# A change to a kernel

A Trainium2 kernel in raw Bass for eight cores. Each change is traced through the code before it is run; then its result is given, and at the end why.

## The inputs

From the reference program:

~~~python
kernel_name = 'mk_prb_d1_jaxref_2048_7d9f79'
def setup_inputs(seed: int = 0):
    np.random.seed(seed)
    _w = jnp.asarray
    def _L0_attn_setup():
        import jax, jax.numpy as jnp
        import numpy as np
        C = 8.0
        B, S, D = (4, 4096, 2048)
        key = jax.random.key(seed)
        k1, k2, k3, k4 = jax.random.split(key, 4)
        x = jax.random.normal(k1, (B, S, D), dtype=jnp.float32)
        std = 1.0 / np.sqrt(D)
        Wa = jax.random.normal(k2, (D, D), dtype=jnp.float32) * std
        Wx = jax.random.normal(k3, (D, D), dtype=jnp.float32) * std
        ba = jnp.zeros((D,), dtype=jnp.float32)
        bx = jnp.zeros((D,), dtype=jnp.float32)
        u = jax.random.uniform(k4, (D,), minval=0.9, maxval=0.999, dtype=jnp.float32)
        Lam = -jnp.log(u ** (-1.0 / C) - 1.0)
        return {'x': x, 'Wa': Wa, 'Wx': Wx, 'ba': ba, 'bx': bx, 'Lam': Lam}
    _L0_attn_in = _L0_attn_setup()
    def _L0_ffn_setup():
        import jax, jax.numpy as jnp
        import numpy as np
        RANK = 64
        SCALING = 1.0 / RANK
        TEMPERATURE = 1.0
        key = jax.random.key(seed)
        k_x, k_a, k_b, k_w = jax.random.split(key, 4)
        B_, S, D = (4, 2048, 2048)
        E, R, O = (8, RANK, 2048)
        x = jax.random.normal(k_x, (B_, S, D), dtype=jnp.float32)
        A = jax.random.normal(k_a, (E, R, D), dtype=jnp.float32) * (1.0 / np.sqrt(D))
        Bw = jax.random.normal(k_b, (E, O, R), dtype=jnp.float32) * 0.02
        Wr = jax.random.normal(k_w, (E, D), dtype=jnp.float32) * (1.0 / np.sqrt(D))
        br = jnp.zeros((E,), dtype=jnp.float32)
        return {'x': x, 'A': A, 'B': Bw, 'Wr': Wr, 'br': br}
    _L0_ffn_in = _L0_ffn_setup()
    _d = {
        "L0_attn_x": _L0_attn_in["x"],
        "L0_attn_Wa": _L0_attn_in["Wa"],
        "L0_attn_Wx": _L0_attn_in["Wx"],
        "L0_attn_ba": _L0_attn_in["ba"],
        "L0_attn_bx": _L0_attn_in["bx"],
        "L0_attn_Lam": _L0_attn_in["Lam"],
        "L0_ffn_A": _L0_ffn_in["A"],
        "L0_ffn_B": _L0_ffn_in["B"],
        "L0_ffn_Wr": _L0_ffn_in["Wr"],
        "L0_ffn_br": _L0_ffn_in["br"],
    }
    _x0 = _d["L0_attn_x"]
    _d["L0_attn_x"] = jax.random.normal(jax.random.fold_in(jax.random.key(seed), 1), (8, 2048, 2048), dtype=_x0.dtype)
    del _x0
    return _d
~~~

## The kernel

This version passes the check below. Parts that the changes do not touch are left out, as marked.

~~~python
import numpy as np
from contextlib import ExitStack
import concourse.bass as bass
import concourse.mybir as mybir
from concourse.bass_utils import run_bass_kernel_spmd
F32 = mybir.dt.float32
BF16 = mybir.dt.bfloat16
F16 = mybir.dt.float16
AF = mybir.ActivationFunctionType
ALU = mybir.AluOpType
AX = mybir.AxisListType.X
S = 2048
D = 2048
ER = 512
EPS = 1e-5
XS = 128.0
NC = 2
NR = 5
LA = 4
# ... lines 20 to 27 left out
class Queue:
    def __init__(self, sem):
        self.sem = sem
        self.items = []
        self.met = {}
    def need(self, toks):
        for t in toks:
            if t is None:
                continue
            if isinstance(t, list):
                self.need(t)
                continue
            sem, v = t
            if self.met.get(id(sem), 0) < v:
                self.met[id(sem)] = v
                self.items.append(("wait", sem.h, v))
    def op(self, name, *args, after=(), inc=True, **kw):
        self.need(after)
        if inc:
            tok = self.sem.bump(1)
            self.items.append(("op", name, args, kw, self.sem.h, 1))
            return tok
        self.items.append(("op", name, args, kw, None, 0))
        return None
    def dma(self, out, in_, sem, after=()):
        self.need(after)
        tok = sem.bump(16)
        self.items.append(("dma", out, in_, sem.h))
        return tok
# ... lines 57 to 61 left out
            "stt": lambda: e.scalar_tensor_tensor,
            "scan": lambda: e.tensor_tensor_scan,
            "copy": lambda: e.tensor_copy, "memset": lambda: e.memset,
# ... lines 65 to 79 left out
def build_nc():
    nc = bass.Bass("TRN2", target_bir_lowering=False)
    def din(name, shape, dt=F32):
        return nc.dram_tensor(name, shape, dt, kind="ExternalInput").ap()
    xin = din("x", [S, D])
    xT = din("xT", [D, S])
    wu = din("wu", [16, 4, 128, 1024])
    apk = din("apk", [D, ER])
    btu = din("btu", [16, 128, 512])
    wr_d = din("wr", [128, 128])
    ba_d = din("ba_t", [128, 16])
    bx_d = din("bx_t", [128, 16])
    lam_d = din("lam_t", [128, 16])
    brb_d = din("brb", [128, 32])
    id_d = din("ident", [128, 128])
# ... lines 95 to 100 stand in the diff
        return Sem(top.enter_context(nc.semaphore(name)))
    def sb(name, shape, dt=F32):
        return top.enter_context(nc.sbuf_tensor(name, shape, dt))
    ident = sb("identf", [128, 128])
    ones = sb("onesf", [128, 128])
    selr = sb("selrf", [128, 8])
    brb = sb("brbf", [128, 32])
    ba = sb("ba_s", [128, 16])
    bx = sb("bx_s", [128, 16])
    lam = sb("lam_s", [128, 16])
    cng = sb("cng", [128, 16])
    epsb = sb("epsb", [128, 1])
    wrhl = sb("wrhl", [128, 512], BF16)
# ... lines 114 to 121 stand in the diff
    g_pr = sb("g_pr", [128, 32])
    g_pm = sb("g_pm", [128, 32])
    g_c1 = sb("g_c1", [128, 32])
    g_c2 = sb("g_c2", [128, 32])
    g_g = sb("g_g", [128, 32])
    g_mx = sb("g_mx", [128, 4])
    g_sm = sb("g_sm", [128, 4])
    g_rc = sb("g_rc", [128, 4])
    g_tm = sb("g_tm", [128, 4])
    xh = [sb(f"xh{j}", [128, 4096], F16) for j in range(7)]
    xl = [sb(f"xl{j}", [128, 4096], F16) for j in range(7)]
# ... lines 133 to 139 stand in the diff
    PE = Queue(newsem("q_pe"))
    ACT = Queue(newsem("q_act"))
    DVE = Queue(newsem("q_dve"))
    POOL = Queue(newsem("q_pool"))
    SP = Queue(newsem("q_sp"))
    def xc(j, kt, lo=False):
        t = xl[j] if lo else xh[j]
        return t[:, kt * 512:kt * 512 + 512]
    def ks(kt):
        return slice(kt * 128, kt * 128 + 128)
    def tcols(c, tb):
        return slice(c * 1024 + tb * 512, c * 1024 + tb * 512 + 512)
    def half(t, j):
        return t[:, j * 512:j * 512 + 512]
    s_cst = newsem("s_cst")
# ... lines 155 to 160 stand in the diff
    s_stg = [newsem(f"s_stg{j}") for j in range(2)]
    x_ok = [[None] * 8 for _ in range(7)]
    x_free = [None] * 7
    row_free = [[None] * 8 for _ in range(7)]
# ... lines 165 to 171 stand in the diff
    for t, d in ((ident, id_d), (ones, on_d), (selr, sel_d), (brb, brb_d),
                 (ba, ba_d), (bx, bx_d), (lam, lam_d)):
        cst = ACT.dma(t[:], d, s_cst)
    wrf = ch[17]
    wr_ld = ACT.dma(wrf[:, 0:128], wr_d, s_ch[17])
    eps_ok = DVE.op("memset", epsb[:], EPS)
    e1 = ACT.op("activation", cng[:], lam[:], AF.Exp, scale=-1.0, after=[cst])
# ... lines 179 to 181 left out
    def wr_view(o):
        return bass.AP(wrhl, o, [[512, 128], [32, 16], [1, 8]])
    wr_src = bass.AP(wrf, 0, [[512, 128], [8, 16], [1, 8]])
    wr1 = ACT.op("activation", wr_view(0), wr_src, AF.Copy, after=[wr_ld, z])
    wr_ok = DVE.op("tensor_tensor", wr_view(8), wr_src, wr_view(0),
                   ALU.subtract, after=[wr_ld, wr1])
# ... lines 188 to 197 stand in the diff
            w.append(st_hist.get("aggr"))
        t = DVE.op("bn_stats", st6[:, 6 * j:6 * j + 6], buf, after=w)
        if j == 3:
            st_hist["aggr"] = DVE.op("bn_aggr", mv[c][:, 2 * i:2 * i + 2],
# ... lines 202 to 346 stand in the diff
        elif kt < 8:
            mh, ml, xt_ok = tmp_view(kt, False), tmp_view(kt, True), tmp_ok[kt]
        else:
            mh, ml, xt_ok = xc(6, kt - 8), xc(6, kt - 8, True), x_ok[6][kt - 8]
        h_mov.append((kt, mh, ml))
        for e in range(4):
            for i, (w, m) in enumerate(((hi, mh), (hi, ml), (lo, mh))):
                p = PE.op("matmul", bank[HB[e]][:], w[:, ks(e)], m,
                          start=(n == 0 and i == 0), stop=(n == 15 and i == 2),
                          skip_group_check=True,
                          after=[a_ok[n], xt_ok,
                                 bank_free[HB[e]] if n == 0 else None],
                          inc=(i == 2 and (e == 3 or n == 15)))
# ... lines 360 to 365 stand in the diff
                    k, m0, m1 = h_mov[n - 3 + g]
                    r = PE.op("matmul", bank[RB][32 * g:32 * g + 32, :],
                              wrhl[:, k * 32:k * 32 + 32], m1 if i else m0,
                              start=(n == 3 and i == 0),
                              stop=(n == 15 and i == 1),
                              skip_group_check=True, tile_position=(0, 32 * g),
                              after=[wr1, wr_ok,
                                     bank_free[RB] if n == 3 else None],
                              inc=(i == 1 and g == 3))
# ... lines 375 to 388 left out
        bank_free[RB] = [lg]
# ... lines 390 to 405 left out
        bank_free[gb] = [t]
# ... lines 407 to 437 left out
    def gated(c, tb, e, buf, free, h_ok, p, gb):
        i = e % 2
        hf = buf["H"][e]
        t = DVE.op("tensor_tensor", hf, hf, bank[gb][:], ALU.mult,
                   after=[h_ok[e], p])
        bank_free[gb] = [t]
# ... lines 444 to 450 stand in the diff
                    after=[h, q])
        free["SG"][i] = [s]
        hg_ok[c, e, tb] = s
        return [h, q, s]
    UNITS = 16
    ITEMS = [(0, "P1"), (0, "P2")]
    for u in range(UNITS):
# ... lines 458 to 463 left out
        ITEMS += [(u, "H2")] if y else []
        if u + 1 < UNITS:
            ITEMS.append((u + 1, "P1"))
        ITEMS += [(u, "H3")] if y else []
        ITEMS += [(u, "P3"), (u, "P4")]
        if u + 1 < UNITS:
            ITEMS.append((u + 1, "P2"))
# ... lines 471 to 477 stand in the diff
    def gate_phase(c, background):
        slot_n[0] = 0
        roles = {0: {"A11": 4, "A12": 5, "A21": 0, "A22": 1, "S1": 2, "S2": 3}}
        for u in range(UNITS):
            p = roles[u]
            roles[u + 1] = {"A11": p["S1"], "A12": p["A11"], "A21": p["A21"],
                            "A22": p["S2"], "S1": p["A12"], "S2": p["A22"]}
        ld, made, idle, split_tok, slot, prod, post = {}, {}, {}, {}, {}, {}, {}
        hg_ld = {}
        def load(u, name, free):
            blk = ("A11", "A12", "A21", "A22").index(name)
            r = roles[u][name]
            ld[u, name] = SP.dma(wf[r][:], wu[u, blk], s_wf[r],
                                 after=[free, wf_free[r]])
            wf_free[r] = []
        def combine(q):
            if q >= NP:
                return
            u, name = ITEMS[q]
            r = roles[u]
            if name == "P6":
                t = DVE.op("tensor_tensor", wf[r["S1"]][:], wf[r["A21"]][:],
                           wf[r["A22"]][:], ALU.add,
                           after=[ld[u, "A21"], ld[u, "A22"],
                                  idle.get((u, "S1")), wf_free[r["S1"]]])
                made[u, "S1"] = t
                made[u, "S2"] = DVE.op("tensor_tensor", wf[r["S2"]][:],
                                       wf[r["S1"]][:], wf[r["A11"]][:],
                                       ALU.subtract,
                                       after=[t, ld[u, "A11"],
                                              idle.get((u, "S2")),
                                              wf_free[r["S2"]]])
                wf_free[r["S1"]] = wf_free[r["S2"]] = []
            if name == "P7":
                made[u, "S3"] = DVE.op("tensor_tensor", wf[r["A21"]][:],
                                       wf[r["A11"]][:], wf[r["A21"]][:],
                                       ALU.subtract, after=[made[u, "S1"]])
            if name == "P3":
                made[u, "S4"] = DVE.op("tensor_tensor", wf[r["A12"]][:],
                                       wf[r["A12"]][:], wf[r["S2"]][:],
                                       ALU.subtract,
                                       after=[made[u, "S2"], split_tok[u, "P2"]])
        def prep(q):
# ... lines 521 to 533 left out
            src, ok = {"P1": ("A11", "A11"), "P2": ("A12", "A12"),
                       "P6": ("S2", "S2"), "P5": ("S1", "S1"),
                       "P7": ("A21", "S3"), "P3": ("A12", "S4"),
                       "P4": ("A22", "A22")}[name]
            tok = ld[u, ok] if ok[0] == "A" else made[u, ok]
# ... lines 539 to 545 stand in the diff
            if n >= UNITS:
                if name == "P4":
                    for x in range(6):
                        wf_free[x] = [h, p, made[u, "S4"]] + split_tok[u, "P3"]
                return
            if name == "P5":
# ... lines 552 to 560 left out
        def product(q):
            u, name = ITEMS[q]
            s = slot[q]
            hi, lo = ring[s][:, 0:1024], ring[s][:, 1024:2048]
            if name[0] == "H":
                kb = int(name[1])
                for o in range(2):
# ... lines 568 to 570 left out
                    for tb in range(2):
                        b = YBK[2 * o + tb]
                        mh, ml = half(hi, tb), half(lo, tb)
                        for i, (wt, m) in enumerate(((bh, mh), (bh, ml), (bl, mh))):
                            p = PE.op("matmul", bank[b][:], wt, m,
                                      start=(kb == 0 and i == 0),
                                      stop=(kb == 3 and i == 2),
                                      skip_group_check=True,
# ... lines 579 to 673 left out
        def finish(hp, blk):
# ... lines 675 to 680 left out
            outs.append((hp, blk, o))
        def stores():
            for hp, blk, o in outs:
                ht = hp + 8 * (blk // 2)
                r = RTB[blk]
                ch_free[r] = [SP.dma(out[ks(ht), tcols(c, blk % 2)], ch[r][:],
# ... lines 687 to 703 stand in the diff
            hp, isx = u // 2, u % 2
            h1, h2 = hp, hp + 8
            if name == "P1":
                copy_out(u, "P1", S1B)
            elif name == "P6":
                copy_out(u, "P6", S2B)
            elif name == "P7":
                copy_out(u, "P7", S1B)
            if not isx:
                if name == "P2":
                    t = add_out(u, "P2", S1B, AB[0])
                    a_t[0] = sig(AB[0], ch[AB[0]][:], ba, h1, t)
                    if hp > 0:
                        scan(hp - 1, 2)
# ... lines 718 to 740 stand in the diff
                    a_t[2] = t
                    for blk, ht in ((0, h1), (3, h2), (1, h1), (2, h2)):
                        a_t[blk] = ACT.op("activation", ch[AB[blk]][:],
# ... lines 744 to 749 stand in the diff
                for blk in range(4):
                    s_t[blk] = ACT.op("activation", ch[SB[blk]][:],
                                      ch[AB[blk]][:], AF.Square,
                                      after=[a_t[blk], ch_free[SB[blk]]])
                    ch_free[SB[blk]] = []
                i_t[0] = i_add
            elif name == "P6":
                for blk in range(4):
# ... lines 758 to 761 left out
                    s_t[blk] = ACT.op("activation", ch[SB[blk]][:],
                                      ch[SB[blk]][:], AF.Sqrt, scale=-1.0,
                                      bias=1.0, after=[s_t[blk]])
# ... lines 765 to 799 left out
        done = [0]
        def step(q):
            combine(q + LA + 1)
            product(q)
            prep(q + LA)
            after_product(q)
            background(q)
            done[0] = q + 1
# ... lines 808 to 1033 stand in the diff
    for b in range(4):
# ... lines 1035 to 1040 stand in the diff
            SP.run(sync)
        @blk.tensor
        def _(tensor):
            PE.run(tensor)
        @blk.scalar
        def _(scalar):
            ACT.run(scalar)
        @blk.vector
        def _(vector):
            DVE.run(vector)
        @blk.gpsimd
        def _(gpsimd):
# ... lines 1053 to 1055 left out
def _prep_shared(inputs):
# ... lines 1057 to 1059 left out
    A = np.asarray(inputs["L0_ffn_A"], f32)
# ... lines 1061 to 1100 left out
~~~

## The check

Each version is built for the chip and then run in the instruction-level simulator with its race detector on. The run must end, and the outputs must be finite and agree with the reference within bounds. A version can fail by a data race, a semaphore race, a deadlock, NaN or inf, wrong values, a read of memory that it has not written, or a refusal by the build. The simulator fills memory that was never written with NaN and refuses most reads of bytes that still belong to an earlier tile.

## Change 1, to the kernel above

~~~diff
--- before.py
+++ after.py
@@ -95,6 +95,8 @@
     on_d = din("ones", [128, 128])
     sel_d = din("selr", [128, 8])
     out = nc.dram_tensor("out", [D, S], F32, kind="ExternalOutput").ap()
+    ad = nc.dram_tensor("ad", [16, 128, 1024], BF16, kind="Internal").ap()
+    xnd = nc.dram_tensor("xnd", [D, 1024], F32, kind="Internal").ap()
     hgd = nc.dram_tensor("hgd", [2, 4, 128, 2048], BF16, kind="Internal").ap()
     top = ExitStack()
     def newsem(name):
@@ -114,8 +116,10 @@
     car = sb("car", [128, 16])
     st6 = sb("st6", [128, 24])
     mv = [sb(f"mv{c}", [128, 16]) for c in range(NC)]
-    sd = sb("sd", [128, 4])
-    rs = sb("rs", [128, 4])
+    sd = sb("sd", [128, 8])
+    rs = sb("rs", [128, 8])
+    rsx = sb("rsx", [128, 8])
+    nbx = sb("nbx", [128, 8])
     g_lt = sb("g_lt", [128, 32])
     g_ls = sb("g_ls", [128, 32])
     g_ex = sb("g_ex", [128, 32])
@@ -133,7 +137,7 @@
     ring = [sb(f"ring{j}", [128, 2048], BF16) for j in range(NR)]
     btb = sb("btb", [128, 2048], BF16)
     wf = [sb(f"wf{j}", [128, 1024]) for j in range(6)]
-    ch = [sb(f"ch{j}", [128, 512]) for j in range(18)]
+    ch = [sb(f"ch{j}", [128, 512]) for j in range(19)]
     aux = [sb(f"aux{j}", [128, 512]) for j in range(2)]
     bank = [top.enter_context(nc.psum_tensor(f"pb{j}", [128, 512], F32))
             for j in range(8)]
@@ -155,6 +159,9 @@
     s_wf = [newsem(f"s_wf{j}") for j in range(6)]
     s_wh = [newsem(f"s_wh{j}") for j in range(12)]
     s_ch = [newsem(f"s_ch{j}") for j in range(18)]
+    s_ar = [newsem(f"s_ar{j}") for j in range(16)]
+    s_ad = [newsem(f"s_ad{j}") for j in range(16)]
+    s_nd = [newsem(f"s_nd{j}") for j in range(2)]
     s_out = [newsem(f"s_out{j}") for j in range(4)]
     s_rg = [newsem(f"s_rg{j}") for j in range(NR)]
     s_aux = [newsem(f"s_aux{j}") for j in range(2)]
@@ -165,7 +172,7 @@
     hg_ok = {}
     wf_free = [[] for _ in range(6)]
     ring_free = [[] for _ in range(NR)]
-    ch_free = [[] for _ in range(18)]
+    ch_free = [[] for _ in range(19)]
     aux_free = [[], []]
     bank_free = [[] for _ in range(8)]
     btb_free = []
@@ -188,10 +195,6 @@
     ch_free[17] = [wr_ok]
     sq0 = ACT.op("activation", sd[:, 0:1], epsb[:], AF.Sqrt, after=[eps_ok])
     st_hist = {}
-    def stat_load(c, i, j, buf, sem, free):
-        row = c * 1024 + i * 128
-        return SP.dma(buf, xin[row:row + 128, j * 512:j * 512 + 512], sem,
-                      after=[free])
     def stat_sum(c, i, j, buf, ld):
         w = [ld]
         if j == 0:
@@ -202,145 +205,186 @@
                                      st6[:], after=[t])
             st_hist[(c, i)] = st_hist["aggr"]
         return t
-    BM, BR = 0, 2
-    def bcast_tile(c, tb, i, dgm, dgr, free):
-        k = 8 * tb + 2 * i
-        t = ACT.op("activation", sd[:, i:i + 1], mv[c][:, k + 1:k + 2], AF.Sqrt,
-                   bias=epsb[:], after=[st_hist[(c, 4 * tb + i)], sq0,
-                                        st_hist.get("dg")])
-        m = DVE.op("tensor_scalar", dgm[:, ks(i)], ident[:], mv[c][:, k:k + 1],
-                   None, ALU.mult, after=[cst, free, st_hist[(c, 4 * tb + i)]])
-        r = DVE.op("reciprocal", rs[:, i:i + 1], sd[:, i:i + 1], after=[t])
-        r = DVE.op("tensor_scalar", dgr[:, ks(i)], ident[:], rs[:, i:i + 1], XS,
-                   ALU.mult, ALU.mult, after=[r])
-        if i == 3:
-            st_hist["dg"] = r
-        PE.op("matmul", bank[BM][:, ks(i)], ones[:], dgm[:, ks(i)], start=True,
-              stop=True, skip_group_check=True, after=[cst, m, bank_free[BM]],
-              inc=False)
-        return PE.op("matmul", bank[BR][:, ks(i)], ones[:], dgr[:, ks(i)],
-                     start=True, stop=True, skip_group_check=True,
-                     after=[r, bank_free[BR]])
-    def bcast_end(p):
-        m = DVE.op("copy", aux[0][:], bank[BM][:], after=[p, aux_free[0]])
-        r = ACT.op("activation", aux[1][:], bank[BR][:], AF.Copy,
-                   after=[p, aux_free[1]])
-        bank_free[BM], bank_free[BR] = [m], [r]
+    BCM, BCR = ch[7], ch[18]
+    def bcast_diag(c, tb, free):
+        w = [st_hist[(c, 4 * tb + 3)], st_hist.get("dg"), cst, free]
+        var = bass.AP(mv[c], 8 * tb + 1, [[16, 128], [2, 4]])
+        t = ACT.op("activation", sd[:, 0:4], var, AF.Sqrt, bias=epsb[:], after=w)
+        r = DVE.op("reciprocal", rs[:, 0:4], sd[:, 0:4], after=[t])
+        for i in range(4):
+            k = 8 * tb + 2 * i
+            DVE.op("tensor_scalar", BCM[:, ks(i)], ident[:], mv[c][:, k:k + 1],
+                   None, ALU.mult, after=w)
+            r = DVE.op("tensor_scalar", BCR[:, ks(i)], ident[:], rs[:, i:i + 1],
+                       XS, ALU.mult, ALU.mult, after=[r])
+        st_hist["dg"] = r
+        return r
+    def bcast(dg):
+        for b, d in ((4, BCM), (5, BCR)):
+            for i in range(4):
+                p = PE.op("matmul", bank[b][:, ks(i)], ones[:], d[:, ks(i)],
+                          start=True, stop=True, skip_group_check=True,
+                          after=[cst, dg, bank_free[b]], inc=(i == 3))
+        m = DVE.op("copy", BCM[:], bank[4][:], after=[p])
+        r = ACT.op("activation", BCR[:], bank[5][:], AF.Copy, after=[p])
+        bank_free[4], bank_free[5] = [m], [r]
         return [m, r]
     wh = [half(wf[j // 2], j % 2) for j in range(12)]
-    CX = (13, 14, 15, 16, 17)
-    XB = {j: wh[j] for j in range(8)}
-    XB.update({12 + j: ch[b][:] for j, b in enumerate(CX)})
-    xb_sem = {j: s_wh[j] for j in range(8)}
-    xb_sem.update({12 + j: s_ch[b] for j, b in enumerate(CX)})
-    POOLS = [list(range(8)), list(range(8)) + [12, 13, 14, 15, 16],
-             [12, 13, 14, 15, 16, 4, 5, 6, 7]]
-    xb_free = {j: [] for j in XB}
-    xb_idle = list(XB)
-    def xb_next(pool):
-        b = next(j for j in xb_idle if j in POOLS[pool])
-        xb_idle.remove(b)
+    XB = wh[:8]
+    xb_free = {j: [] for j in range(8)}
+    xb_idle = list(range(8))
+    def xb_next():
+        b = xb_idle.pop(0)
         return b, XB[b]
     def xb_give(b, toks):
         xb_free[b] = list(toks)
         xb_idle.append(b)
-    def split(src, ready, j, kt, extra=()):
-        w = [ready, x_free[j], row_free[j][kt], list(extra)]
+    def split(src, ready, j, kt):
+        w = [ready, x_free[j], row_free[j][kt]]
         t = ACT.op("activation", xc(j, kt), src, AF.Copy, after=w)
-        p = POOL.op("tensor_tensor", xc(j, kt, True), src, xc(j, kt),
-                    ALU.subtract, after=w + [t])
+        p = DVE.op("tensor_tensor", xc(j, kt, True), src, xc(j, kt),
+                   ALU.subtract, after=w + [t])
         x_ok[j][kt] = [t, p]
         return [t, p]
-    def x_load(pool, c, tb, kt):
-        b, v = xb_next(pool)
-        ld = SP.dma(v, xT[ks(kt), tcols(c, tb)], xb_sem[b], after=[xb_free[b]])
-        return b, v, ld
-    def x_norm(v, ld, bc):
-        t = DVE.op("tensor_tensor", v, v, aux[0][:], ALU.subtract, after=[ld, bc])
-        return DVE.op("tensor_tensor", v, v, aux[1][:], ALU.mult, after=[t])
-    x1_ld = {}
-    def x_first_load(c, n):
-        x1_ld[n] = x_load(0, c, 0, KORD[n])
-    def x_first(c, n, bc):
-        kt = KORD[n]
-        b, v, ld = x1_ld[n]
-        t = x_norm(v, ld, bc)
-        xb_give(b, split(v, t, 0 if kt < 8 else 4, kt % 8))
-        aux_free[0] = aux_free[1] = [t]
     TMP = (3, 4, 5, 6, 7, 8, 9, 10)
     tmp_ok = [None] * 8
     chx = [t[:].bitcast(F16) for t in ch]
     def tmp_view(kt, lo):
         return half(chx[TMP[kt]], 1 if lo else 0)
-    held = {}
-    x2_ld = {}
-    def x_second_load(c, kt):
-        pool = 1 if kt < 6 else 2
-        x2_ld[kt] = (x_load(pool, c, 1, kt), x_load(pool, c, 1, kt + 8))
-    def x_second(c, kt, bc):
-        pool = 1 if kt < 6 else 2
-        (b1, B12, l1), (b2, B22, l2) = x2_ld[kt]
-        n1 = x_norm(B12, l1, bc)
-        n2 = x_norm(B22, l2, bc)
-        aux_free[0] = aux_free[1] = [n2]
+    def combos(kt, B12, n1, B22, n2):
         w = [n1, ch_free[TMP[kt]]]
         t = ACT.op("activation", tmp_view(kt, False), B12, AF.Copy, after=w)
-        p12 = POOL.op("tensor_tensor", tmp_view(kt, True), B12,
-                      tmp_view(kt, False), ALU.subtract, after=w + [t])
-        tmp_ok[kt] = [t, p12]
+        d12 = DVE.op("tensor_tensor", tmp_view(kt, True), B12,
+                     tmp_view(kt, False), ALU.subtract, after=w + [t])
+        tmp_ok[kt] = [t, d12]
         s22 = split(B22, n2, 6, kt)
-        b3, T1 = xb_next(pool)
+        b3, T1 = xb_next()
         q = DVE.op("tensor_tensor", T1, B12, xc(0, kt), ALU.subtract,
                    after=[n1, xb_free[b3], x_ok[0][kt]])
         q = DVE.op("tensor_tensor", T1, T1, xc(0, kt, True), ALU.subtract, after=[q])
-        sT1 = split(T1, q, 5, kt)
-        b4, T3 = xb_next(pool)
+        b4, T3 = xb_next()
         q3 = DVE.op("tensor_tensor", T3, B22, B12, ALU.subtract,
                     after=[n1, n2, xb_free[b4]])
-        xb_give(b1, [t, p12, q3])
-        b5, T2 = xb_next(pool)
+        sT1 = split(T1, q, 5, kt)
+        b5, T2 = xb_next()
         q2 = DVE.op("tensor_tensor", T2, B22, T1, ALU.subtract,
                     after=[n2, q, xb_free[b5]])
-        b6, X3 = xb_next(pool)
+        xb_give(b4, split(T3, q3, 2, kt))
+        xb_give(b3, sT1 + [q2])
+        b6, X3 = xb_next()
         q4 = DVE.op("tensor_tensor", X3, xc(4, kt), T2, ALU.subtract,
                     after=[q2, xb_free[b6], x_ok[4][kt]])
         q5 = DVE.op("tensor_tensor", X3, X3, xc(4, kt, True), ALU.add, after=[q4])
+        xb_give(b5, split(T2, q2, 1, kt) + [q4])
         xb_give(b6, split(X3, q5, 3, kt))
-        xb_give(b2, s22 + [q2])
-        xb_give(b3, sT1 + [q2])
-        held[kt] = (b4, T3, q3, b5, T2, q2, q4)
-    def x_third(kt):
-        b4, T3, q3, b5, T2, q2, q4 = held[kt]
-        xb_give(b5, split(T2, q2, 1, kt, [a_done[2 * kt]]) + [q4])
-        xb_give(b4, split(T3, q3, 2, kt, [a_done[2 * kt + 1]]))
+        return [t, d12, q3], s22 + [q2, q3]
+    XN = {0: (2, 5), 1: (1, 3)}
+    land_free = [[] for _ in range(6)]
+    land = {}
+    xn_ok = {}
+    tr_done = {}
+    def xn_tile(tb, i, hf):
+        t = (xh if i < 2 else xl)[XN[tb][hf]]
+        return bass.AP(t, 0, [[4096, 128], [1, 4096]]).bitcast(F32).rearrange(
+            "p (k c) -> p k c", k=8)[:, :, (i % 2) * 128:(i % 2) * 128 + 128]
+    def land_load(p):
+        f = p % 6
+        row = (p // 2) * 128
+        land[p] = SP.dma(wf[f][:], xin[row:row + 128,
+                                       (p % 2) * 1024:(p % 2) * 1024 + 1024],
+                         s_wf[f], after=[land_free[f]])
+    def norm_tile(i):
+        for j in range(4):
+            p = 2 * i + j // 2
+            a = stat_sum(0, i, j, half(wf[p % 6], j % 2), land[p])
+        a = st_hist[(0, i)]
+        t = ACT.op("activation", sd[:, i:i + 1], mv[0][:, 2 * i + 1:2 * i + 2],
+                   AF.Sqrt, bias=epsb[:], after=[a, sq0])
+        r = DVE.op("reciprocal", rs[:, i:i + 1], sd[:, i:i + 1], after=[t])
+        r = DVE.op("tensor_scalar", rsx[:, i:i + 1], rs[:, i:i + 1], XS, None,
+                   ALU.mult, after=[r])
+        r = DVE.op("stt", nbx[:, i:i + 1], mv[0][:, 2 * i:2 * i + 1], -1.0,
+                   rsx[:, i:i + 1], ALU.mult, ALU.mult, after=[r])
+        for h in range(2):
+            p = 2 * i + h
+            t = ACT.op("activation", xn_tile(i // 4, i % 4, h),
+                       wf[p % 6][:].rearrange("p (k c) -> p k c", k=8),
+                       AF.Identity, scale=rsx[:, i:i + 1], bias=nbx[:, i:i + 1],
+                       after=[r])
+            land_free[p % 6] = [t]
+        xn_ok[i // 4, i % 4] = t
+    def transposed(tb, kt, b):
+        for i in range(4):
+            p = PE.op("matmul", bank[b][:, ks(i)],
+                      xn_tile(tb, i, kt // 8)[:, kt % 8, :], ident[:],
+                      start=True, stop=True, skip_group_check=True,
+                      after=[cst, xn_ok[tb, i], bank_free[b]], inc=(i == 3))
+        row_free[XN[tb][kt // 8]][kt % 8] = p
+        return p
+    def x_first0(n):
+        kt = KORD[n]
+        b = n % 3
+        p = transposed(0, kt, b)
+        bank_free[b] = split(bank[b][:], p, 0 if kt < 8 else 4, kt % 8)
+    def x_second0(kt):
+        p1 = transposed(1, kt, 0)
+        p2 = transposed(1, kt + 8, 2)
+        b, B12 = xb_next()
+        t = ACT.op("activation", B12, bank[0][:], AF.Copy, after=[p1, xb_free[b]])
+        bank_free[0] = [t]
+        f1, f2 = combos(kt, B12, t, bank[2][:], p2)
+        xb_give(b, f1)
+        bank_free[2] = f2
+    nd_ok = {}
+    x1_ld, x2_ld = {}, {}
+    def xn_load(tb, kt):
+        b, v = xb_next()
+        ld = SP.dma(v, xnd[ks(kt), tb * 512:tb * 512 + 512], s_wh[b],
+                    after=[xb_free[b], nd_ok[tb, kt]])
+        return b, v, ld
+    def x_first1(n):
+        kt = KORD[n]
+        b, v, ld = x1_ld[n]
+        xb_give(b, split(v, ld, 0 if kt < 8 else 4, kt % 8))
+    def x_second1_load(kt):
+        x2_ld[kt] = (xn_load(1, kt), xn_load(1, kt + 8))
+    def x_second1(kt):
+        (b1, B12, l1), (b2, B22, l2) = x2_ld[kt]
+        f1, f2 = combos(kt, B12, l1, B22, l2)
+        xb_give(b1, f1)
+        xb_give(b2, f2)
     KORD = [k for i in range(8) for k in (i, i + 8)]
     HB = (4, 5, 6, 7)
     RB = 3
     AST = (0, 1, 2)
-    a_ld, a_ok, a_done = {}, {}, {}
-    def a_view(n, lo):
-        t = xl[1 + n % 2] if lo else xh[1 + n % 2]
-        r = n // 2
-        return t[:].bitcast(BF16)[:, r * 512:r * 512 + 512]
+    rg = [half(r[:].bitcast(F32), j) for r in ring for j in range(2)]
+    btf = btb[:].bitcast(F32)
+    AR = [x.bitcast(BF16) for x in
+          rg[0:4] + wh[8:12] + [half(btf, 0), half(btf, 1)] + rg[4:10]]
+    a_ld, a_ok, a_done, ad_ok = {}, {}, {}, {}
+    ar_free = [[] for _ in range(16)]
     def a_load(n):
         f = AST[n % 3]
         kt = KORD[n]
         a_ld[n] = SP.dma(ch[f][:], apk[ks(kt), :], s_ch[f], after=[ch_free[f]])
     def a_row(n):
         f = AST[n % 3]
-        w = [a_ld[n], x_free[1 + n % 2]]
-        t = ACT.op("activation", a_view(n, False), ch[f][:], AF.Copy, after=w)
-        p = POOL.op("tensor_tensor", a_view(n, True), ch[f][:],
-                    a_view(n, False), ALU.subtract, after=w + [t])
+        hi, lo = half(AR[n], 0), half(AR[n], 1)
+        w = [a_ld[n], ar_free[n]]
+        t = ACT.op("activation", hi, ch[f][:], AF.Copy, after=w)
+        p = DVE.op("tensor_tensor", lo, ch[f][:], hi, ALU.subtract, after=w + [t])
         ch_free[f] = [t, p]
         a_ok[n] = [t, p]
+        ad_ok[n] = POOL.dma(ad[n], AR[n], s_ad[n], after=[t, p])
+    def a_again(n):
+        a_ok[n] = [SP.dma(AR[n], ad[n], s_ar[n], after=[ad_ok[n], ar_free[n]])]
     h_mov = []
     h_done = {}
     def h_step(c, tb, n):
         kt = KORD[n]
         if n == 0:
             h_mov.clear()
-        hi, lo = a_view(n, False), a_view(n, True)
+        hi, lo = half(AR[n], 0), half(AR[n], 1)
         if tb == 0:
             j = 0 if kt < 8 else 4
             mh, ml, xt_ok = xc(j, kt % 8), xc(j, kt % 8, True), x_ok[j][kt % 8]
@@ -360,6 +404,7 @@
                 if n == 15 and i == 2:
                     h_done[e] = p
         a_done[n] = p
+        ar_free[n] = [p] + ([ad_ok[n]] if c == 0 else [])
         if n % 4 == 3:
             for i in range(2):
                 for g in range(4):
@@ -444,7 +489,7 @@
         sg = buf["SG"][i]
         hi, lo = half(sg, 0), half(sg, 1)
         h = ACT.op("activation", hi, hf, AF.Copy, after=[t, free["SG"][i]])
-        q = POOL.op("tensor_tensor", lo, hf, hi, ALU.subtract,
+        q = DVE.op("tensor_tensor", lo, hf, hi, ALU.subtract,
                     after=[t, h, free["SG"][i]])
         o = hgd[c, e].rearrange("p (w t n) -> p w t n", w=2, t=2)[:, :, tb, :]
         s = ACT.dma(o, sg.rearrange("p (w n) -> p w n", w=2), s_stg[i],
@@ -471,7 +516,7 @@
     NP = len(ITEMS)
     B_, C_ = 2, 3
     S1B, S2B = 0, 1
-    AB, IB, SB, XSB, RTB = (2, 3, 4, 5), (6, 6, 7, 8), (9, 10, 11, 12), 13, (14, 15, 16, 17)
+    AB, IB, SB, XSB, RTB = (2, 3, 4, 5), (6, 6, 13, 8), (9, 10, 11, 12), 13, (14, 15, 16, 17)
     YBK = (4, 5, 6, 7)
     slot_n = [0]
     car_ok = {}
@@ -539,7 +584,7 @@
             hi, lo = ring[s][:, 0:1024], ring[s][:, 1024:2048]
             w = [tok, ring_free[s]]
             h = ACT.op("activation", hi, wf[r[src]][:], AF.Copy, after=w)
-            p = POOL.op("tensor_tensor", lo, wf[r[src]][:], hi, ALU.subtract,
+            p = DVE.op("tensor_tensor", lo, wf[r[src]][:], hi, ALU.subtract,
                         after=w + [h])
             split_tok[u, name] = [h, p]
             n = u + 1
@@ -687,17 +732,17 @@
                                      s_out[blk], after=[o])]
             outs.clear()
         def bt_load(hp, o):
-            ch_t = SP.dma(aux[o][:], btu[hp + 8 * o], s_aux[o], after=[aux_free[o]])
-            bt_ld[o] = ch_t
+            bt_ld[o] = SP.dma(ch[XSB][:], btu[hp + 8 * o], s_ch[XSB],
+                              after=[ch_free[XSB]])
         bt_ld = {}
         def bt_split(hp, o):
             hi = btb[:, o * 1024:o * 1024 + 512]
             lo = btb[:, o * 1024 + 512:o * 1024 + 1024]
             w = [bt_ld[o], btb_free]
-            h = ACT.op("activation", hi, aux[o][:], AF.Copy, after=w)
-            p = POOL.op("tensor_tensor", lo, aux[o][:], hi, ALU.subtract,
-                        after=w + [h])
-            aux_free[o] = [h, p]
+            h = ACT.op("activation", hi, ch[XSB][:], AF.Copy, after=w)
+            p = DVE.op("tensor_tensor", lo, ch[XSB][:], hi, ALU.subtract,
+                       after=w + [h])
+            ch_free[XSB] = [h, p]
             bt_ok[hp] = bt_ok.get(hp, []) + [h, p]
         def after_product(q):
             u, name = ITEMS[q]
@@ -718,23 +763,24 @@
                         finish(hp - 1, 0)
                         finish(hp - 1, 1)
                 elif name == "P6":
-                    bt_load(hp, 0)
-                    bt_load(hp, 1)
                     if hp > 0:
                         scan(hp - 1, 3)
                         finish(hp - 1, 2)
+                        bt_load(hp, 0)
                 elif name == "P5":
-                    bt_split(hp, 0)
                     if hp > 0:
                         finish(hp - 1, 3)
+                    else:
+                        bt_load(hp, 0)
                 elif name == "P7":
                     t = add_out(u, "P7", S1B, AB[3])
                     a_t[3] = sig(AB[3], ch[AB[3]][:], ba, h2, t)
                     stores()
+                    bt_split(hp, 0)
+                    bt_load(hp, 1)
                 elif name == "P3":
                     t = add_out(u, "P3", S2B, AB[1])
                     a_t[1] = sig(AB[1], ch[AB[1]][:], ba, h1, t)
-                    bt_split(hp, 1)
                 elif name == "P4":
                     t = sig(AB[2], bank[u % 2][:], ba, h2, prod[u, "P4"])
                     bank_free[u % 2] = [t]
@@ -744,6 +790,7 @@
                                           ch[AB[blk]][:], AF.Exp,
                                           scale=cng[:, ht:ht + 1],
                                           after=[a_t[blk], cng_ok])
+                    bt_split(hp, 1)
                 return
             if name == "P2":
                 i_add = add_out(u, "P2", S1B, IB[0])
@@ -808,226 +855,227 @@
         def begin():
             load(0, "A11", None)
             load(0, "A12", None)
-        def rest_of_phase():
-            load(0, "A21", None)
-            load(0, "A22", None)
-            combine(2)
-            for q in range(done[0], NP):
-                step(q)
         return begin, prep, product, after_product, load, combine, step
     def half_b(ap):
         return ap.bitcast(BF16)
-    rg = [half(r[:].bitcast(F32), j) for r in ring for j in range(2)]
-    def g_buf1():
-        w = rg[4:10] + [ch[11][:], ch[12][:]]
-        f = [ring_free[2 + j // 2] for j in range(6)] + [ch_free[11], ch_free[12]]
+    def g_bufs(blocks, f):
+        w = [ch[j][:] for j in blocks]
         b = {"LG": w[0], "H": w[1:5], "GX": w[5], "SG": [half_b(w[6]), half_b(w[7])]}
         fr = {"LG": f[0], "H": f[1:5], "GX": f[5], "SG": [f[6], f[7]]}
         return b, fr
-    def g_buf2():
-        w = [ch[j][:] for j in (6, 7, 8, 9, 10, 11, 12, 13)]
-        hd = [h_done[e] for e in range(5)]
-        f = [ch_free[j] + hd for j in (6, 7, 8, 9, 10, 11, 12, 13)]
-        b = {"LG": w[0], "H": w[1:5], "GX": w[5], "SG": [half_b(w[6]), half_b(w[7])]}
-        fr = {"LG": f[0], "H": f[1:5], "GX": f[5], "SG": [f[6], f[7]]}
-        return b, fr
-    AH = 3
-    XH = 4
-    def bcast_all(c, tb, pool):
-        b0, dm = xb_next(pool)
-        b1, dr = xb_next(pool)
-        for i in range(4):
-            p = bcast_tile(c, tb, i, dm, dr, xb_free[b0] + xb_free[b1])
-        xb_give(b0, [p])
-        xb_give(b1, [p])
-        return bcast_end(p)
-    bc1, bc2 = [None], [None]
-    fed = {"xl": 0, "x": 0, "al": 0, "a": 0}
-    def feed_loads(c, xl_, al_):
-        while True:
-            xm = min(xl_, 16, fed["x"] + 6)
-            am = min(al_, 16, fed["a"] + 3)
-            if fed["xl"] < xm and (fed["xl"] <= fed["al"] or fed["al"] >= am):
-                x_first_load(c, fed["xl"])
-                fed["xl"] += 1
-            elif fed["al"] < am:
-                a_load(fed["al"])
-                fed["al"] += 1
-            else:
-                return
-    def feed(c, xl_, x_, al_, a_):
-        feed_loads(c, xl_, al_)
-        x_, a_ = min(x_, fed["xl"]), min(a_, fed["al"])
-        while fed["x"] < x_ or fed["a"] < a_:
-            if fed["x"] < x_ and (fed["x"] <= fed["a"] or fed["a"] >= a_):
-                x_first(c, fed["x"], bc1[0])
-                fed["x"] += 1
-            else:
-                a_row(fed["a"])
-                fed["a"] += 1
-        feed_loads(c, xl_, al_)
-    ST2 = (11, 12, 14, 15)
+    GB1 = (11, 12, 13, 14, 15, 16, 17, 2)
+    GB2 = (6, 7, 8, 9, 10, 11, 12, 13)
     def x_and_h(c, gp):
         begin, prep, product, after_product, load, combine, step = gp
-        if c == 0:
-            begin()
         for n in range(16):
             if c == 0:
-                b = ST2[n % 4]
-                ld = stat_load(0, 4 + n // 4, n % 4, ch[b][:], s_ch[b], ch_free[b])
-                feed(c, n + XH + 4, n + XH, n + AH + 3, n + AH)
-                ch_free[b] = [stat_sum(0, 4 + n // 4, n % 4, ch[b][:], ld)]
+                if n < 4:
+                    for p in (10 + 2 * n, 11 + 2 * n):
+                        if p < 16:
+                            land_load(p)
+                if n + 4 < 16:
+                    a_load(n + 4) if n + 4 >= 3 else None
+                if n < 4:
+                    norm_tile(4 + n)
+                if n == 1:
+                    for k in (4, 5, 6, 7):
+                        ar_free[k] = list(land_free[4 + (k - 4) // 2])
+                if n == 3:
+                    for j in range(8):
+                        xb_free[j] = list(land_free[j // 2])
+                if n + 2 < 16:
+                    x_first0(n + 2)
+                if n + 2 < 16:
+                    a_row(n + 2)
+                if n == 10:
+                    x_second0(0)
+                if n == 13:
+                    x_second0(1)
             else:
-                feed(c, n + 8 + 6, n + 8, n + AH + 3, n + AH)
-                if n == 8:
-                    bc2[0] = bcast_all(c, 1, 1)
-                if n in (9, 10):
-                    x_second_load(c, n - 9)
-                if n == 12:
-                    x_second(c, 0, bc2[0])
+                if n + 10 < 16:
+                    x1_ld[n + 10] = xn_load(0, KORD[n + 10])
+                if n + 6 < 16:
+                    x_first1(n + 6)
+                if n + 6 < 16:
+                    a_again(n + 6)
+                if n in (8, 11, 14):
+                    x_second1_load((n - 8) // 3)
+                if n in (10, 13):
+                    x_second1((n - 10) // 3)
             h_step(c, 0, n)
-        if c == 0:
-            for b in (14, 15):
-                xb_free[b - 1] = list(ch_free[b])
-            x_second_load(0, 0)
-            x_second_load(0, 1)
-            bc2[0] = bcast_all(c, 1, 1)
-            x_second(c, 0, bc2[0])
-        buf, free = g_buf1()
+        buf, free = g_bufs(GB1, [list(ch_free[j]) for j in GB1])
         lg, hok = h_out(buf, free)
         gts = None
         for n in range(16):
             kt = n // 2
-            if n % 2 == 0:
-                if kt > 0:
-                    x_third(kt - 1)
-                if kt + 2 < 8:
-                    x_second_load(c, kt + 2)
-                if kt + 1 < 8:
-                    x_second(c, kt + 1, bc2[0])
-                if kt == 7:
-                    for w in (0, 1):
-                        wf_free[w] = xb_free[2 * w] + xb_free[2 * w + 1]
-                    load(0, "A21", None)
-                    load(0, "A22", None)
+            if n % 2 == 0 and kt + 2 < 8:
+                if c == 0:
+                    x_second0(kt + 2)
+                else:
+                    x_second1(kt + 2)
+                    if kt + 3 < 8:
+                        x_second1_load(kt + 3)
+            if n == 12:
+                for w in range(4):
+                    wf_free[w] = xb_free[2 * w] + xb_free[2 * w + 1]
+                load(0, "A21", None)
+                load(0, "A22", None)
             h_step(c, 1, n)
+            if n == 8:
+                wf_free[4] = ar_free[4] + ar_free[5]
+                wf_free[5] = ar_free[6] + ar_free[7]
+                begin()
             if n == 3:
                 gts = gates(logits_t(buf, lg, 1), 1)
-            if n in (6, 8, 10, 12):
-                e = (n - 6) // 2
+            if n in (5, 7, 9, 11):
+                e = (n - 5) // 2
                 last = gated(c, 0, e, buf, free, hok,
                              gate_rows(e, gts, buf, free, 1), 1)
-            if n == 5:
-                prep(0)
-            if n == 9:
-                prep(1)
-            if n == 11:
-                product(0)
-                after_product(0)
-        x_third(7)
-        for w in (2, 3):
-            wf_free[w] = xb_free[2 * w] + xb_free[2 * w + 1]
-        for j, b in enumerate(CX):
-            ch_free[b] = ch_free[b] + xb_free[12 + j]
+            if n in (11, 13):
+                s = (n - 11) // 2
+                ring_free[s] = ar_free[2 * s] + ar_free[2 * s + 1]
+                prep(s)
+        for s in (2, 3, 4):
+            ring_free[s] = ar_free[6 + 2 * s] + ar_free[7 + 2 * s]
+        btb_free[:] = ar_free[8] + ar_free[9]
         al = last + free["SG"][0] + free["SG"][1] + free["GX"] + [gts]
-        for s in (2, 3, 4):
-            ring_free[s] = list(al)
-        ch_free[11] = ch_free[12] = list(al)
+        for j in GB1:
+            ch_free[j] = list(al)
         hd = [h_done[e] for e in range(5)]
         for b in TMP:
             ch_free[b] = ch_free[b] + hd
     def tail_gates(c):
-        buf, free = g_buf2()
+        buf, free = g_bufs(GB2, [list(ch_free[j]) for j in GB2])
         lg, hok = h_out(buf, free)
         st = {}
         def run(q):
-            if q == 1:
+            if q == 0:
                 st["g"] = gates(logits_t(buf, lg, 4), 4)
-            elif q in (2, 3, 4, 5):
-                e = q - 2
+            elif q in (1, 2, 3, 4):
+                e = q - 1
                 last = gated(c, 1, e, buf, free, hok,
                              gate_rows(e, st["g"], buf, free, 4), 4)
                 if e == 3:
                     al = last + free["SG"][0] + free["SG"][1] + free["GX"]
-                    for j in range(6, 14):
+                    for j in GB2:
                         ch_free[j] = list(al)
         return run
-    ST_LD = ("P2", "P6", "P5", "P7", "P3")
-    st_n = {"ld": 0, "sum": 0}
-    st_tok = {}
-    def later_stats(q):
-        u, name = ITEMS[q]
-        lds = u % 2 == 1 and name in ST_LD
-        sums = (u % 2 == 1 and name in ("P5", "P7", "P3", "P4")) or \
-            (u % 2 == 0 and u > 0 and name == "P2")
-        if sums and st_n["sum"] < st_n["ld"]:
-            n = st_n["sum"]
-            b = n % 2
-            aux_free[b] = [stat_sum(1, n // 4, n % 4, aux[b][:], st_tok[n])]
-            st_n["sum"] += 1
-        if lds and st_n["ld"] < 32:
-            n = st_n["ld"]
-            b = n % 2
-            st_tok[n] = stat_load(1, n // 4, n % 4, aux[b][:], s_aux[b], aux_free[b])
-            st_n["ld"] += 1
+    todo = [("st", n) for n in range(32)]
+    norms = {tb: [(tb, kt) for kt in KORD] for tb in range(2)}
+    loaded = []
+    aux_at = [0, 0]
+    bc = {"tb": 0, "stage": 0, "tok": None, "last": []}
+    def later_tokens(t, wa):
+        while loaded and loaded[0][2] <= t - 2:
+            task, b, _, ld = loaded.pop(0)
+            if task[0] == "st":
+                n = task[1]
+                aux_free[b] = [stat_sum(1, n // 4, n % 4, aux[b][:], ld)]
+                aux_at[b] = t
+            else:
+                _, tb, kt = task
+                v = aux[b][:]
+                q = DVE.op("tensor_tensor", v, v, BCM[:], ALU.subtract,
+                           after=[ld, bc["tok"]])
+                q = DVE.op("tensor_tensor", v, v, BCR[:], ALU.mult, after=[q])
+                bc["last"] = [q]
+                nd_ok[tb, kt] = POOL.dma(xnd[ks(kt), tb * 512:tb * 512 + 512], v,
+                                         s_nd[b], after=[q])
+                aux_free[b] = [nd_ok[tb, kt]]
+                aux_at[b] = t + 2
+        tb = bc["tb"]
+        if bc["stage"] == 1:
+            bc["tok"] = bcast(bc["dg"])
+            bc["stage"] = 2
+        elif bc["stage"] == 0 and tb < 2 and wa and (1, 4 * tb + 3) in st_hist:
+            bc["dg"] = bcast_diag(1, tb, bc["last"] + ch_free[7])
+            bc["stage"] = 1
+        elif bc["stage"] == 2 and not norms[tb] and \
+                not any(x[0][0] == "nm" for x in loaded):
+            bc["tb"], bc["stage"] = tb + 1, 0
+        for b in range(2):
+            if aux_at[b] > t or any(x[1] == b for x in loaded):
+                continue
+            tb = bc["tb"]
+            if bc["stage"] == 2 and norms[tb]:
+                _, kt = norms[tb].pop(0)
+                ld = SP.dma(aux[b][:], xT[ks(kt), tcols(1, tb)], s_aux[b],
+                            after=[aux_free[b]])
+                loaded.append((("nm", tb, kt), b, t, ld))
+            elif todo:
+                task = todo.pop(0)
+                n = task[1]
+                row = 1024 + (n // 4) * 128
+                ld = SP.dma(aux[b][:], xin[row:row + 128,
+                                           (n % 4) * 512:(n % 4) * 512 + 512],
+                            s_aux[b], after=[aux_free[b]])
+                loaded.append((task, b, t, ld))
     tails = {}
+    bgt = [0]
     def bg0(q):
         tails[0](q)
-        later_stats(q)
         u, name = ITEMS[q]
+        if q >= 6 and not (bc["tb"] == 2):
+            later_tokens(bgt[0], u % 2 == 0 and name != "P1")
+            bgt[0] += 1
         if u == UNITS - 1:
             if name == "P7":
                 for j in range(8):
                     xb_free[j] = list(wf_free[j // 2])
-                bc1[0] = bcast_all(1, 0, 0)
-                for k in fed:
-                    fed[k] = 0
-                feed(1, 6, 0, 0, 0)
+                for n in range(8):
+                    x1_ld[n] = xn_load(0, KORD[n])
             if name == "H2":
-                feed(1, 6, 1, 0, 0)
+                x_first1(0)
             if name == "H3":
-                feed(1, 8, 3, 0, 0)
+                for s in (0, 1):
+                    ar_free[2 * s] = ar_free[2 * s + 1] = list(ring_free[s])
+                for n in (4, 5, 6, 7):
+                    ar_free[n] = list(wf_free[4 + (n - 4) // 2])
+                ar_free[8] = ar_free[9] = list(btb_free)
+                for n in range(4):
+                    a_again(n)
+                x_first1(1)
             if name == "P3":
-                feed(1, 11, 5, 3, 1)
+                for n in (2, 3, 4):
+                    x_first1(n)
+                for n in (8, 9):
+                    x1_ld[n] = xn_load(0, KORD[n])
+                for n in (4, 5):
+                    a_again(n)
+            if name == "P4":
+                x_first1(5)
+                for s in (2, 3, 4):
+                    ar_free[6 + 2 * s] = ar_free[7 + 2 * s] = list(ring_free[s])
     def bg1(q):
         tails[1](q)
-    for n in range(16):
-        b = n % 12
-        ld = stat_load(0, n // 4, n % 4, wh[b], s_wh[b],
-                       st_hist.get(("wh", b)))
-        st_hist["ld", n] = ld
-        if n >= 4:
-            m = n - 4
-            st_hist["wh", m % 12] = stat_sum(0, m // 4, m % 4, wh[m % 12],
-                                             st_hist["ld", m])
-    for m in range(12, 16):
-        st_hist["wh", m % 12] = stat_sum(0, m // 4, m % 4, wh[m % 12],
-                                         st_hist["ld", m])
-    for b in range(8):
-        xb_free[b] = [st_hist["wh", b]]
-    for w in (4, 5):
-        wf_free[w] = [st_hist["wh", 2 * w], st_hist["wh", 2 * w + 1]]
-    feed(0, 3, 0, 2, 0)
+    def go_on(gp):
+        begin, prep, product, after_product, load, combine, step = gp
+        combine(2)
+        for q in range(2, LA):
+            combine(q + 1)
+            prep(q)
+        for q in range(NP):
+            step(q)
+    for p in range(6):
+        land_load(p)
+    for n in range(3):
+        a_load(n)
     for i in range(4):
-        p = bcast_tile(0, 0, i, ch[16][:], ch[17][:], ch_free[17])
-    xb_free[15] = xb_free[16] = [p]
-    bc1[0] = bcast_end(p)
+        norm_tile(i)
+        for p in (6 + 2 * i, 7 + 2 * i):
+            if p < 10:
+                land_load(p)
+    a_row(0)
+    x_first0(0)
+    a_load(3)
+    x_first0(1)
+    a_row(1)
     gp0 = gate_phase(0, bg0)
     x_and_h(0, gp0)
     tails[0] = tail_gates(0)
-    def go_on(gp):
-        begin, prep, product, after_product, load, combine, step = gp
-        combine(2)
-        for q in range(2, LA + 1):
-            combine(q + 1)
-            prep(q)
-        for q in range(1, NP):
-            step(q)
     go_on(gp0)
-    for j, b in enumerate(CX):
-        xb_free[12 + j] = list(ch_free[b])
+    xb_idle.sort()
     gp1 = gate_phase(1, bg1)
-    gp1[0]()
     x_and_h(1, gp1)
     tails[1] = tail_gates(1)
     go_on(gp1)
@@ -1035,6 +1083,10 @@
         SP.need([(s_out[b], s_out[b].n)])
     for i in range(2):
         SP.need([(s_stg[i], s_stg[i].n)])
+    for i in range(16):
+        POOL.need([(s_ad[i], s_ad[i].n)])
+    for i in range(2):
+        POOL.need([(s_nd[i], s_nd[i].n)])
     with nc.Block("all") as blk:
         @blk.sync
         def _(sync):
~~~

### Trace

1. Hunks in order.
 - DRAM `ad` and `xnd` are added; `sd` and `rs` are widened; `rsx`, `nbx` and `ch[18]` are added; semaphores `s_ar`, `s_ad`, `s_nd` are added.
 - `stat_load` and the old broadcast go; `bcast_diag`/`bcast` use `ch[7]`, `ch[18]` and banks 4 and 5.
 - The first half of x is normalised in token layout in `wf`, kept in slots 2, 5, 1, 3, and transposed through banks 0 to 2.
 - A rows live in `AR` (ring, wf 4/5, btb), are spilled to `ad` and read again.
 - The lo-part subtractions in `split`, `combos`, `a_row`, `gated`, `prep` and `bt_split` move from POOL to DVE.
 - `IB[2]` goes from 7 to 13; `bt_load` moves from `aux` to `ch[XSB]`, which is `ch[13]`, with new call places.
 - The gate buffers become `GB1` (11..17, 2) and `GB2` (6..13); the tail gates run at q 0 to 4.
 - `later_tokens` writes `xnd`; final waits are added on POOL.

2. Space, in bytes per partition. The x slots take 114688, ring 20480, btb 4096, wf 24576, ch 19*2048 = 38912 and aux 4096, together 206848. The small tensors come to about 3972, so the total is 210820. The Trainium skill (SBUF page) gives about 208 KiB usable, 212992. It fits with about 2100 to spare.

3. Are the landing buffers safe? `land_load(p)` uses f = p % 6. p=6,7 reuse f 0,1 after `norm_tile(0)`. p=10,11 at n=0 reuse f 4,5 after tile 2. p=14,15 at n=2 reuse f 2,3 after tile 4, normalised at n=0. At n=3 tile 7 reads p=14,15, and only then does `xb_free` take `land_free`. `ar_free[4..7]` is set at n=1 after tile 5, and `a_row(4)` comes at n=2. Ordered.

4. Do the splits overwrite untransposed tiles? A tile stores 8 chunks of 256 fp32. Chunk k covers bytes 1024k to 1024k+1023, exactly fp16 row k of the slot. `transposed` sets `row_free[XN[tb][kt // 8]][kt % 8] = p`, and `split` waits for it. `x_second0(0)` at n=10 transposes tb 1 rows 0 and 8 before writing slots 1 and 3. Closed by `row_free`.

5. Do ACT and DVE meet in bank 2? In `combos`, B22 is `bank[2]`. ACT reads it in `split`; the DVE subtraction waits for that `t`. Later DVE readers `q3` and `q2` stand behind that wait in the DVE queue. The bank is released by `s22 + [q2, q3]`. Each DVE instruction has one PSUM input, as the PSUM page requires. No collision here.

6. Does `xb_next` run dry in c=1? Eight loads leave 0 idle; H2 gives 1, H3 2, P3 5 then 3 after two loads, P4 4. At n=0..5 it stays at 4; after n=9 it is 6; `x_second1(0)` dips to 3 and ends at 8. Never empty.

7. Does `bcast` in banks 4 and 5 cut into H accumulation? The diagonal is made only for even u and name other than P1, and the matmuls come at the next item. From (u,P2) that item is P6, when `finish(hp-1, 0)` and `finish(hp-1, 1)` have been issued. From (u,P4) it is (u+1,P2), before H0. The exact bank releases are left out. Each A spill has its own semaphore, and `a_again` waits for `ad_ok[n]`.

8. Who else owns `ch[13]` when `bt_load` first writes it? `GB2 = (6, 7, 8, 9, 10, 11, 12, 13)`, and in `g_bufs` w[7] is `ch[13]`, used as `SG[1]`. `tail_gates` calls `gated` for e = q - 1 at q 1..4 with i = e % 2, so e=1 at q=2 and e=3 at q=4 write `SG[1]`, and `ACT.dma(o, sg...)` reads it. `ch_free[j] = list(al)` for GB2 runs only at e == 3, in the background of q=4.

9. When does the first `bt_load` run? ITEMS starts with two entries, P1 and P2 of u=0. The lines that append P6, P5, P7 are partly left out, but they precede the visible `(u, "H2")` line. `combine(2)` makes the P6 operands, so P6 is q=2. Without H items for u=0, P5 and P7 take q=3 and q=4. If one H item stood between, P5 would be at q=4. In both cases `after_product(q)` runs before `background(q)` within `step`, so `bt_load(0, 0)` is issued before `ch_free[13]` is updated.

10. What does that DMA wait for? `after=[ch_free[XSB]]` holds the list set at the end of `x_and_h`, `for j in GB1: ch_free[j] = list(al)`. These are the tb 0 gate tokens. Nothing names the e=1 staging of q=2: its ACT hi, its DVE lo or its store on `s_stg[1]`. Could earlier SP waits cover it? The `prep` loads may carry later ACT and DVE counts, which would cover hi and lo. They carry no count of `s_stg[1]`, and the store is an ACT-issued DMA whose end that semaphore reports. The DMA page states that DMAs have no order without the completion semaphore. So the DMA write of `ch[13]` and the store's read of it are unordered.

11. Is there a second meeting? At P7 (q=4) `bt_split(0, 0)` sets `ch_free[13]`, and `bt_load(0, 1)` issues a DMA into `ch[13]`. Then `background(4)` runs `gated` with e=3: ACT writes `hi` of `SG[1]` with `after=[t, free["SG"][i]]`, where `free` is GB2's private list holding the e=1 store. It does not hold the `bt_load` token. An SP DMA write and ACT/DVE writes land in the same 2048 bytes with no wait between them, and `bt_split(0, 1)` at P4 reads the result. Before the change bt used `aux`, so `ch[13]` was not loaded in this window.

12. Weighing. The double use of `ch[13]` by `XSB` and `IB[2]` depends on omitted lines and gives no firm fault. The double ownership with `GB2` does rest on printed waits and arises in the first unit of phase 0. It would also corrupt values, but the race detector meets the unordered accesses first. The forecast is a data race on `ch[13]` between the `btu` load and the tail gates' staging buffer.

Verdict before the run: it fails with a data race (chance of passing: 8 in 100).

### Result

The version failed with a data race.

~~~text
RaceCondition: Single-core race (core 0)
WRITE(ch13) without proper synchronization with prior op WRITE(ch13) that updates s_ch13 to 16, but this WRITE only waited on s_ch13 >= 0. The prior op is SDMA packets on HWDGE queue of SP (qSPDynamicHW) engines 0,1,2,3,4,5,6,7,8,9,10,11,12,13,14,15 (#40 on engine 0).
Prior Instruction I-135 :  SP DMACopy out=[dt.float32@ch13_set:[[512, 128], [1, 512]]] in=[dt.float32@btu_set:[[512, 128], [1, 512]]] queue=qSPDynamicHW mode=Copy oob_is_err=True cce_op=AluOpType.bypass single_packet=False ant_dge_precooked=True  update:S[s_ch13]+=16
Current Instruction I-9377 : ACT Activation out=[dt.bfloat16@ch13_set:[[1024, 128], [1, 512]]] in=[dt.float32@ch8_set:[[512, 128], [1, 512]], 0, 1, 0] func=ActivationFunctionType.Copy  update:S[q_act]++1
~~~

## Trying a fix

Step 10 found it. I-135 is `bt_load(0, 0)` writing `ch[13]`; I-9377 reads `ch8`, H[1] of `GB2`, so it is the e=1 `hi` write into `SG[1]`. It waits on no `s_ch13` count. One owner has to leave `ch[13]` until q=4, which also mends step 11.

~~~diff
--- before.py
+++ after.py
@@ -865,5 +865,5 @@
         return b, fr
     GB1 = (11, 12, 13, 14, 15, 16, 17, 2)
-    GB2 = (6, 7, 8, 9, 10, 11, 12, 13)
+    GB2 = (6, 7, 8, 9, 10, 11, 12, 17)
     def x_and_h(c, gp):
         begin, prep, product, after_product, load, combine, step = gp
~~~

`SG[1]` of the tail gates moves to `ch[17]`, released by the same `GB1` tokens as `ch[13]` and freed again with `al` at q=4. Its other role, `RTB[3]`, likely starts only with the outputs of the first pair, after q=4. Both `btu` loads then have `ch[13]` alone in that window. No space is added. The remaining risk is a hidden fault, chiefly `IB[2]` sharing `ch[13]` with `XSB`, or the new spills. Chance of passing: 60 in 100.

The patched version passed the check.

The run confirms that with `SG[1]` of the tail gates in `ch[17]` the reported race and any later one are gone; it was not run on a chip. The patch cures the fault and adds no wait. It gives up no part of the change. That `RTB[3]` starts only after q=4 was guessed from left-out lines, and the run raised no objection. The feared clash of `IB[2]` with `XSB` did not show.

## Why change 1 failed

The rule comes from the message and the code: where a DMA and an engine use the same bytes of a buffer and one of them writes, the two uses must be ordered, whichever of the two comes first. Here `after=[ch_free[XSB]]` holds only the `GB1` tokens, and the gates' private `free["SG"]` names no load. In the original kernel `btu` went to `aux`, so this load never met the staging in `ch[13]`. A chip is harmed too: the code leaves the writes unordered, so the copy can overwrite `btu` data, or the load the staged values.

The trace in hindsight. The right cause was found; steps 8 to 10 decided it. One detail in step 4 is false: a tile does not store 8 chunks of 256 fp32. `xn_tile` gives it 8 chunks of 128, and two tiles share each 1024-byte row. Row k is still chunk k, so the step's conclusion stands. Step 10 left open that `prep` loads "may carry later ACT and DVE counts, which would cover hi and lo"; the message shows that `hi` of e=1 was not covered, and names that write rather than the store's read which the step settled on. The e=3 meeting of step 11 was not run to a report; the patched version lacks it, since its `GB2` omits 13. Steps 7 and 9 leaned on left-out ITEMS and `finish` lines, though step 9 tried both placements. The space sum of step 2, 210820 bytes, recounts correctly.

To carry over. When a load moves into a buffer that another phase holds through its own copied free list, check that the load is ordered after the phase's earlier uses, and that the phase's later uses are ordered after the load and the reads of what it loaded. A chain of waits is enough; a shared list updated only at the phase's end gives neither order.
